# A change to a kernel

A Trainium2 kernel in Tile for eight cores. Each change is traced through the code before it is run; then its result is given, and at the end why.

## The reference

~~~python
import numpy as np
import jax
import jax.numpy as jnp
def _softmax(x, axis=-1):
    return jax.nn.softmax(x, axis=axis)
def _gelu(x):
    return jax.nn.gelu(x, approximate=True)
def _silu(x):
    return jax.nn.silu(x)
def _sigmoid(x):
    return jax.nn.sigmoid(x)
def _layernorm(x, axis=-1, eps=1e-05):
    m = jnp.mean(x, axis=axis, keepdims=True)
    v = jnp.var(x, axis=axis, keepdims=True)
    return (x - m) / jnp.sqrt(v + eps)
def _scatter_add(tgt, idx, src, axis=0):
    return tgt.at[idx].add(src)
def _segment_sum(src, seg, n):
    return jax.ops.segment_sum(src, seg, n)
kernel_name = 'mk_adaln_d1_jaxref_r4_f8030c'
def setup_float32(seed: int=0):
    np.random.seed(seed)
    _w = jnp.asarray
    def _L0_attn_setup():
        import jax, jax.numpy as jnp
        import numpy as np
        BATCH, SEQ, D_MODEL, D_STATE = (4, 1024, 512, 256)
        key = jax.random.key(0)
        kx, kb, kc = jax.random.split(key, 3)
        x = jax.random.normal(kx, (BATCH, SEQ, D_MODEL), dtype=jnp.float32)
        B = jax.random.normal(kb, (D_STATE, D_MODEL), dtype=jnp.float32) * 0.01
        C = jax.random.normal(kc, (D_MODEL, D_STATE), dtype=jnp.float32) * 0.01
        D = jnp.zeros((D_MODEL,), dtype=jnp.float32)
        return {'x': x, 'B': B, 'C': C, 'D': D}
    _L0_attn_in = _L0_attn_setup()
    def _L0_ffn_setup():
        import jax, jax.numpy as jnp
        import numpy as np
        E = 8
        K = 2
        DIM = 512
        INTER = 352
        N_SHARED = 2
        STD = 0.02
        key = jax.random.key(0)
        ks = jax.random.split(key, 9)
        B, S = (2, 512)
        return {'x': jax.random.normal(ks[0], (B, S, DIM), dtype=jnp.float32), 'gate_w': jax.random.normal(ks[1], (E, DIM), dtype=jnp.float32) * STD, 'router_bias': jnp.zeros((E,), dtype=jnp.float32), 'W1': jax.random.normal(ks[2], (E, DIM, INTER), dtype=jnp.float32) * STD, 'W3': jax.random.normal(ks[3], (E, DIM, INTER), dtype=jnp.float32) * STD, 'W2': jax.random.normal(ks[4], (E, INTER, DIM), dtype=jnp.float32) * STD, 'sw1': jax.random.normal(ks[5], (N_SHARED * INTER, DIM), dtype=jnp.float32) * STD, 'sw3': jax.random.normal(ks[6], (N_SHARED * INTER, DIM), dtype=jnp.float32) * STD, 'sw2': jax.random.normal(ks[7], (DIM, N_SHARED * INTER), dtype=jnp.float32) * STD}
    _L0_ffn_in = _L0_ffn_setup()
    _L0_c = _w((lambda *s: np.random.randn(*s).astype(np.float32) * 0.05)(1, 512))
    _L0_wmod = _w((lambda *s: np.random.randn(*s).astype(np.float32) * 0.05)(512, 6 * 512) * 512 ** (-0.5))
    _d = {'L0_attn_x': _L0_attn_in['x'], 'L0_attn_B': _L0_attn_in['B'], 'L0_attn_C': _L0_attn_in['C'], 'L0_attn_D': _L0_attn_in['D'], 'L0_ffn_gate_w': _L0_ffn_in['gate_w'], 'L0_ffn_router_bias': _L0_ffn_in['router_bias'], 'L0_ffn_W1': _L0_ffn_in['W1'], 'L0_ffn_W3': _L0_ffn_in['W3'], 'L0_ffn_W2': _L0_ffn_in['W2'], 'L0_ffn_sw1': _L0_ffn_in['sw1'], 'L0_ffn_sw3': _L0_ffn_in['sw3'], 'L0_ffn_sw2': _L0_ffn_in['sw2'], 'L0_c': _L0_c, 'L0_wmod': _L0_wmod}
    _x0 = _d['L0_attn_x']
    _d['L0_attn_x'] = jax.random.normal(jax.random.fold_in(jax.random.key(0), 1), (1, 2048, 512), dtype=_x0.dtype)
    del _x0
    return _d
def reference_float32(L0_attn_x, L0_attn_B, L0_attn_C, L0_attn_D, L0_ffn_gate_w, L0_ffn_router_bias, L0_ffn_W1, L0_ffn_W3, L0_ffn_W2, L0_ffn_sw1, L0_ffn_sw3, L0_ffn_sw2, L0_c, L0_wmod):
    def _L0_attn_ref(x, B, C, D):
        import jax, jax.numpy as jnp
        import numpy as np
        BATCH, SEQ, D_MODEL, D_STATE = (4, 1024, 512, 256)
        state = jnp.tanh(jnp.einsum('bsd,nd->bsn', x, B))
        return jnp.einsum('bsn,dn->bsd', state, C) + D * x
    def _L0_ffn_ref(x, gate_w, router_bias, W1, W3, W2, sw1, sw3, sw2):
        import jax, jax.numpy as jnp
        import numpy as np
        E = 8
        K = 2
        DIM = 512
        INTER = 352
        N_SHARED = 2
        STD = 0.02
        B, S, D = x.shape
        X = x.reshape(-1, D)
        T = X.shape[0]
        logits = jnp.einsum('td,ed->te', X, gate_w)
        scores = jax.nn.sigmoid(logits)
        sel = scores + router_bias[None, :]
        _, idx = jax.lax.top_k(sel, K)
        w = jnp.take_along_axis(scores, idx, axis=1)
        w = w / jnp.clip(jnp.sum(w, axis=-1, keepdims=True), 1e-12)
        gate_full = jnp.zeros((T, E), dtype=w.dtype).at[jnp.arange(T)[:, None], idx].set(w)
        h1 = jnp.einsum('td,edh->eth', X, W1)
        h3 = jnp.einsum('td,edh->eth', X, W3)
        y = jnp.einsum('eth,ehd->etd', jax.nn.silu(h1) * h3, W2)
        out = jnp.einsum('etd,te->td', y, gate_full)
        shared = jnp.einsum('th,dh->td', jax.nn.silu(jnp.einsum('td,hd->th', X, sw1)) * jnp.einsum('td,hd->th', X, sw3), sw2)
        out = out + shared
        return out.reshape(B, S, D)
    x = L0_attn_x
    mod = (_silu(L0_c) @ L0_wmod).reshape(L0_c.shape[0], 6, 1, -1)
    sa, ca, ga, sb, cb, gb = (mod[:, 0], mod[:, 1], mod[:, 2], mod[:, 3], mod[:, 4], mod[:, 5])
    ga = (2 * (ga >= 0) - 1) * jnp.maximum(jnp.abs(ga), 0.25)
    gb = (2 * (gb >= 0) - 1) * jnp.maximum(jnp.abs(gb), 0.25)
    h = _layernorm(x, axis=-1) * (1 + ca) + sa
    x = x + ga * _L0_attn_ref(h, L0_attn_B, L0_attn_C, L0_attn_D)
    h = _layernorm(x, axis=-1) * (1 + cb) + sb
    x = x + gb * _L0_ffn_ref(h, L0_ffn_gate_w, L0_ffn_router_bias, L0_ffn_W1, L0_ffn_W3, L0_ffn_W2, L0_ffn_sw1, L0_ffn_sw3, L0_ffn_sw2)
    return x
_drawn_inputs = setup_float32
def setup_float32(seed=0):
    import zlib
    import numpy as np
    out = dict(_drawn_inputs(seed))
    spreads = {'L0_attn_D': (0.0, 0.325), 'L0_ffn_router_bias': (0.0, 0.8)}
    factors = {'L0_attn_B': 6.532,
     'L0_attn_C': 6.521,
     'L0_ffn_gate_w': 8.0,
     'L0_ffn_W1': 7.96,
     'L0_ffn_W3': 7.806,
     'L0_ffn_W2': 7.794,
     'L0_ffn_sw1': 3.999,
     'L0_ffn_sw3': 3.911,
     'L0_ffn_sw2': 3.904}
    for name, (base, spread) in spreads.items():
        noise = np.random.default_rng([zlib.crc32(name.encode()), seed]).standard_normal(out[name].shape)
        drawn = base * np.exp(spread * noise) if base else spread * noise
        out[name] = jnp.asarray(drawn.astype(out[name].dtype))
    for name, factor in factors.items():
        out[name] = (out[name] * factor).astype(out[name].dtype)
    return out
def setup_inputs():
    return {k: jnp.asarray(v).astype(jnp.bfloat16) for k, v in setup_float32(0).items()}
def reference(**inputs):
    out = reference_float32(**{k: v.astype(jnp.float32) for k, v in inputs.items()})
    return jax.tree.map(lambda v: v.astype(jnp.bfloat16), out)
~~~

## The kernel

This version passes the check below.

~~~python
from concourse import mybir
import concourse.bass as bass
from concourse.libnrt import PhysicalAddress, get_dma_mask_from_physical, logical_to_physical_core_id
BF = mybir.dt.bfloat16
F32 = mybir.dt.float32
I32 = mybir.dt.int32
ACT = mybir.ActivationFunctionType
ALU = mybir.AluOpType
PE = mybir.EngineType.PE
ENGINES = {PE, mybir.EngineType.Activation, mybir.EngineType.DVE, mybir.EngineType.SP}
G8 = [list(range(8))]
T = 256
D = 512
E = 8
HID = 352
SH = 704
MO = (0, 128, 224)
def input_shard_spec():
    every = ("core_a", "core_b", "hbm")
    return {"L0_attn_x": (None, every, None), "L0_wmod": (None, every)}
def kernel(tc, ins, outs):
    nc = tc.nc
    v, s, g, pe = nc.vector, nc.scalar, nc.gpsimd, nc.tensor
    out = outs[0]
    with (
        tc.sbuf_pool(name="keep", bufs=1) as K,
        tc.sbuf_pool(name="work", bufs=3) as W,
        tc.psum_pool(name="ps", bufs=1) as PS,
        tc.manual_schedule(engines=ENGINES),
    ):
        banks = [PS.tile([128, 512], F32, name=f"bank{i}") for i in range(8)]
        def f2(i):
            return banks[i][:].rearrange("p (i f) -> p i f", i=2)
        def b4(i):
            return banks[i][:].bitcast(BF).rearrange("p (c f) -> p c f", c=4)
        c_sb = K.tile([128, 4], BF, name="c_sb")
        wm = K.tile([128, 4, 384], BF, name="wm")
        x_sb = K.tile([128, 2, D], BF, name="x_sb")
        b_sb = K.tile([128, 2, D], BF, name="b_sb")
        cc_sb = K.tile([128, 4, 256], BF, name="cc_sb")
        d_row = K.tile([4, 128], BF, name="d_row")
        gw_sb = K.tile([8, D], BF, name="gw_sb")
        rb_bc = K.tile([128, E], BF, name="rb_bc")
        sw1 = K.tile([128, 6, D], BF, name="sw1")
        sw3 = K.tile([128, 6, D], BF, name="sw3")
        sw2 = K.tile([128, 4, SH], BF, name="sw2")
        w1 = [K.tile([128, 4, HID], BF, name=f"w1_{e}") for e in range(E)]
        w3 = [K.tile([128, 4, HID], BF, name=f"w3_{e}") for e in range(E)]
        w2 = [K.tile([128, 3, D], BF, name=f"w2_{e}") for e in range(E)]
        ident = K.tile([128, 128], BF, name="ident")
        ones = K.tile([128, 128], BF, name="ones")
        upper = K.tile([128, 128], BF, name="upper")
        iota_r = K.tile([128, 256], BF, name="iota_r")
        iota_c = K.tile([128, 2], F32, name="iota_c")
        mhalf = K.tile([128, 2], F32, name="mhalf")
        warm = K.tile([128, 2], F32, name="warm")
        s.dma_start(out=c_sb[:], in_=ins["L0_c"][0].rearrange("(p k) -> p k", k=4))
        nc.sync.dma_start(out=wm[:], in_=ins["L0_wmod"][:, :].rearrange("(p k) n -> p k n", k=4))
        v.memset(warm[:], 0.0)
        s.activation(warm[:, 0:1], warm[:, 1:2], ACT.Sigmoid)
        nc.sync.dma_start(out=x_sb[:], in_=ins["L0_attn_x"][0].rearrange("(a p) d -> p a d", p=128))
        nc.sync.dma_start(out=b_sb[:], in_=ins["L0_attn_B"][:, :].rearrange("(a p) d -> p a d", p=128))
        nc.sync.dma_start(out=cc_sb[:], in_=ins["L0_attn_C"][:, :].rearrange("(a p) d -> p a d", p=128))
        s.dma_start(out=gw_sb[:], in_=ins["L0_ffn_gate_w"][:, :])
        s.dma_start(out=d_row[:], in_=ins["L0_attn_D"][:].rearrange("(c p) -> c p", p=128))
        s.dma_start(out=rb_bc[:], in_=ins["L0_ffn_router_bias"][:].unsqueeze(0).to_broadcast([128, E]))
        v.memset(ident[:], 0.0)
        g.affine_select(out=ident[:], in_=ident[:], compare_op=ALU.not_equal, fill=1.0, base=0, pattern=[[-1, 128]], channel_multiplier=1)
        v.memset(ones[:], 1.0)
        v.memset(mhalf[:], -0.5)
        g.affine_select(out=upper[:], in_=ones[:], compare_op=ALU.is_gt, fill=0.0, base=0, pattern=[[1, 128]], channel_multiplier=-1)
        g.iota(iota_r[:], pattern=[[1, 256]], base=1, channel_multiplier=0, allow_small_or_imprecise_dtypes=True)
        g.iota(iota_c[:], pattern=[[128, 2]], base=1, channel_multiplier=1, allow_small_or_imprecise_dtypes=True)
        v.memset(banks[0][:], 0.0)
        for e in range(E):
            v.memset(w2[e][0:32, 2, :], 0.0)
        def spin(n):
            for _ in range(n):
                pe.matmul(banks[7][:, 0:128], ones[:], ones[:], start=True, stop=True)
        sg = K.tile([128, 4], F32, name="sg")
        scf = K.tile([128, 4], F32, name="scf")
        sc = K.tile([128, 4, 2], BF, name="sc")
        s.activation(sg[:], c_sb[:], ACT.Sigmoid)
        v.tensor_tensor(scf[:], sg[:], c_sb[:], ALU.mult)
        v.tensor_copy(sc[:, :, 0], scf[:])
        v.tensor_tensor(sc[:, :, 1], scf[:], sc[:, :, 0], ALU.subtract)
        spin(24)
        mp = banks[0][:, 0:6].rearrange("p (q i) -> p q i", i=2)
        for q in range(3):
            for k in range(4):
                pe.matmul(mp[:, q, :], wm[:, k, q * 128:(q + 1) * 128], sc[:, k, :], start=(k == 0), stop=(k == 3))
        mine = K.tile([128, 3], F32, name="mine")
        mods = K.tile([128, 8, 3], F32, name="mods")
        v.tensor_reduce(mine[:], mp[:], mybir.AxisListType.X, ALU.add)
        with tc.collective(replica_groups=G8, shared_outs=[mods[:]], sems=1) as cc:
            (recv,) = cc.sems
            inc = cc.remote_dma_broadcast_einops(mods[:], mine[:], remote_sem=recv, repeat="R p f -> S p R f")
            cc.wait_inc(recv, inc, acquire=[mods[:]])
        st1 = K.tile([128, 2, 6], F32, name="st1")
        mv1 = K.tile([128, 2, 2], F32, name="mv1")
        rs1 = K.tile([128, 2], F32, name="rs1")
        nm1 = K.tile([128, 2], F32, name="nm1")
        xf = K.tile([128, 2, D], F32, name="xf")
        xhi = K.tile([128, 2, D], BF, name="xhi")
        xlo = K.tile([128, 2, D], BF, name="xlo")
        def rstd(js, mv, rs, nm):
            v.tensor_scalar(rs[:, js], mv[:, js, 1], 1e-5, None, ALU.add)
            g.tensor_tensor(rs[:, js], rs[:, js], mhalf[:, js], ALU.pow)
            v.scalar_tensor_tensor(nm[:, js], mv[:, js, 0], -1.0, rs[:, js], ALU.mult, ALU.mult)
        hold = v.bn_stats(st1[:, 0, :], x_sb[:, 0, :])
        v.bn_stats(st1[:, 1, :], x_sb[:, 1, :])
        for j in range(2):
            v.bn_aggr(mv1[:, j, :], st1[:, j, :])
        rstd(slice(0, 2), mv1, rs1, nm1)
        def after(dma, inst):
            tc.add_manual_dep(dma.ins, inst.ins.name, mybir.DependencyInfo(mybir.DependencyClass.Sync, mybir.DependencyReason.DATA), reason="the broadcast first")
        for t, n in ((sw1, "L0_ffn_sw1"), (sw3, "L0_ffn_sw3")):
            q = nc.sync.dma_start(out=t[:, 0:5, :], in_=ins[n][0:640, :].rearrange("(a p) d -> p a d", p=128))
            if t is sw1:
                after(q, hold)
            nc.sync.dma_start(out=t[0:64, 5, :], in_=ins[n][640:704, :])
        nc.sync.dma_start(out=sw2[:], in_=ins["L0_ffn_sw2"][:, :].rearrange("(a p) h -> p a h", p=128))
        for e in range(E):
            nc.sync.dma_start(out=w1[e][:], in_=ins["L0_ffn_W1"][e].rearrange("(c p) h -> p c h", p=128))
            nc.sync.dma_start(out=w3[e][:], in_=ins["L0_ffn_W3"][e].rearrange("(c p) h -> p c h", p=128))
        for e in range(E):
            nc.sync.dma_start(out=w2[e][:, 0:2, :], in_=ins["L0_ffn_W2"][e, 0:256, :].rearrange("(c p) d -> p c d", p=128))
            nc.sync.dma_start(out=w2[e][32:128, 2, :], in_=ins["L0_ffn_W2"][e, 256:352, :])
        def flip(i, src, js=(0, 1)):
            pt = b4(i)
            for j in js:
                for c in range(4):
                    pe.transpose(pt[:, c, j * 128:(j + 1) * 128], src[:, j, c * 128:(c + 1) * 128], ident[:])
            return pt
        bT = K.tile([128, 4, 256], BF, name="bT")
        spin(8)
        s.copy(bT[:], flip(1, b_sb))
        gwT = K.tile([128, 4, E], BF, name="gwT")
        d_f = K.tile([128, 4], F32, name="d_f")
        pt = banks[0][:, 16:64].bitcast(BF)
        for c in range(4):
            pe.transpose(pt[:, c * E:(c + 1) * E], gw_sb[:, c * 128:(c + 1) * 128], ident[0:8, 0:8])
        pe.transpose(pt[:, 32:36], d_row[:], ident[0:4, 0:4])
        v.tensor_copy(gwT[:], pt[:, 0:32].rearrange("p (c e) -> p c e", c=4))
        v.tensor_copy(d_f[:], pt[:, 32:36])
        cT = K.tile([128, 2, D], BF, name="cT")
        pt = banks[2][:].bitcast(BF).rearrange("p (n d) -> p n d", n=2)
        for n in range(2):
            for c in range(4):
                pe.transpose(pt[:, n, c * 128:(c + 1) * 128], cc_sb[:, c, n * 128:(n + 1) * 128], ident[:])
        for j in range(2):
            v.tensor_scalar(xhi[:, j, :], x_sb[:, j, :], mv1[:, j, 0:1], rs1[:, j:j + 1], ALU.subtract, ALU.mult)
            s.activation(xf[:, j, :], x_sb[:, j, :], ACT.Identity, bias=nm1[:, j:j + 1], scale=rs1[:, j:j + 1])
        v.tensor_copy(cT[:], pt)
        xhiT = K.tile([128, 4, T], BF, name="xhiT")
        xloT = K.tile([128, 4, T], BF, name="xloT")
        xcT = K.tile([128, 4, T], BF, name="xcT")
        v.tensor_copy(xhiT[:], flip(3, xhi))
        for j in range(2):
            v.tensor_tensor(xlo[:, j, :], xf[:, j, :], xhi[:, j, :], ALU.subtract)
        dD = K.tile([128, 4, 128], BF, name="dD")
        for c in range(4):
            v.tensor_scalar(dD[:, c, :], ident[:], d_f[:, c:c + 1], None, ALU.mult)
        parts = (xhiT, xcT, xloT)
        pr = f2(5)
        def pre(i):
            for n in range(2):
                for c in range(4):
                    pe.matmul(pr[:, n, :], bT[:, c, n * 128:(n + 1) * 128], parts[i][:, c, :], start=(i == 0 and c == 0 and n == 0), stop=(i == 2 and c == 3), skip_group_check=True)
        def skip(i):
            for j in range(2):
                for c in range(4):
                    pe.matmul(banks[6 + j][:, c * 128:(c + 1) * 128], parts[i][:, c, j * 128:(j + 1) * 128], dD[:, c, :], start=(i == 0 and c == 0), stop=False, skip_group_check=True)
        pre(0)
        m6 = mods[:].rearrange("p r f -> p (r f)").rearrange("p (j c) -> p j c", c=4)
        for c in range(4):
            if c < 3:
                v.tensor_scalar(xcT[:, c, :], xhiT[:, c, :], m6[:, 1, c:c + 1], m6[:, 0, c:c + 1], ALU.mult, ALU.add)
            else:
                s.activation(xcT[:, c, :], xhiT[:, c, :], ACT.Identity, bias=m6[:, 0, c:c + 1], scale=m6[:, 1, c:c + 1])
        s.copy(xloT[:], flip(4, xlo))
        skip(0)
        pre(1)
        pre(2)
        swT = [K.tile([128, 4, SH], BF, name=f"swT{i}") for i in range(2)]
        def turn13(i, c, bk, copy):
            pt = banks[bk][:].bitcast(BF)
            t = (sw1, sw3)[i]
            for a in range(6):
                hp = 128 if a < 5 else 64
                pe.transpose(pt[:, a * 128:a * 128 + hp], t[0:hp, a, c * 128:(c + 1) * 128], ident[0:hp, 0:hp])
            copy(swT[i][:, c, :], pt[:, 0:SH])
        sw2T = K.tile([128, 6, D], BF, name="sw2T")
        def turn2(a, bk, copy):
            pt = banks[bk][:].bitcast(BF).rearrange("p (i d) -> p i d", i=2)
            for i in range(2):
                hp = 128 if a + i < 5 else 64
                for c in range(4):
                    pe.transpose(pt[0:hp, i, c * 128:(c + 1) * 128], sw2[:, c, (a + i) * 128:(a + i) * 128 + hp], ident[:])
            if a < 4:
                copy(sw2T[:, a:a + 2, :], pt)
            else:
                copy(sw2T[:, 4, :], pt[:, 0, :])
                copy(sw2T[0:64, 5, :], pt[0:64, 1, :])
        skip(1)
        skip(2)
        sgn = K.tile([128, 2, 4], F32, name="sgn")
        gab = K.tile([128, 2, 4], F32, name="gab")
        gh = K.tile([128, 2, 2, 4], BF, name="gh")
        v.tensor_scalar(sgn[:], m6[:, 2::3, :], 0.0, 2.0, ALU.is_ge, ALU.mult)
        v.scalar_tensor_tensor(gab[:], m6[:, 2::3, :], -1.0, m6[:, 2::3, :], ALU.mult, ALU.max)
        v.tensor_scalar(gab[:], gab[:], 0.25, None, ALU.max)
        v.scalar_tensor_tensor(gab[:], sgn[:], -1.0, gab[:], ALU.add, ALU.mult)
        v.tensor_copy(gh[:, 0], gab[:])
        v.tensor_tensor(gh[:, 1], gab[:], gh[:, 0], ALU.subtract)
        g_bc = K.tile([128, 2, D], F32, name="g_bc")
        def spread(i, bk):
            for c in range(4):
                for h in range(2):
                    pe.matmul(banks[bk][:, c * 128:(c + 1) * 128], gh[:, h, i, c:c + 1].to_broadcast([128, 128]), ident[:], start=(h == 0), stop=(h == 1))
            s.copy(g_bc[:, i, :], banks[bk][:])
        stf = K.tile([128, 2, T], F32, name="stf")
        shi = K.tile([128, 2, T], BF, name="shi")
        slo = K.tile([128, 2, T], BF, name="slo")
        for n in range(2):
            s.activation(stf[:, n, :], pr[:, n, :], ACT.Tanh)
            v.tensor_copy(shi[:, n, :], stf[:, n, :])
            v.tensor_tensor(slo[:, n, :], stf[:, n, :], shi[:, n, :], ALU.subtract)
        spread(0, 1)
        turn13(0, 0, 2, s.copy)
        turn13(0, 1, 3, v.tensor_copy)
        one_c = K.tile([128, 4], F32, name="one_c")
        gmf = K.tile([128, 4, E], F32, name="gmf")
        gm = K.tile([128, 2, 4, E], BF, name="gm")
        sbp = K.tile([128, 2, 4], BF, name="sbp")
        x1 = K.tile([128, 2, D], F32, name="x1")
        st2 = K.tile([128, 2, 6], F32, name="st2")
        mv2 = K.tile([128, 2, 2], F32, name="mv2")
        rs2 = K.tile([128, 2], F32, name="rs2")
        nm2 = K.tile([128, 2], F32, name="nm2")
        for j in range(2):
            for n in range(2):
                for i, st in enumerate((shi, slo)):
                    pe.matmul(banks[6 + j][:], st[:, n, j * 128:(j + 1) * 128], cT[:, n, :], start=False, stop=(i == 1 and n == 1), skip_group_check=True)
        turn13(0, 2, 4, s.copy)
        turn13(0, 3, 5, s.copy)
        spread(1, 1)
        for c in range(4):
            turn13(1, c, 2 + c, s.copy if c < 3 else v.tensor_copy)
        for j in range(2):
            v.tensor_tensor(x1[:, j, :], banks[6 + j][:], g_bc[:, 0, :], ALU.mult)
            v.tensor_tensor(x1[:, j, :], x1[:, j, :], x_sb[:, j, :], ALU.add)
            v.bn_stats(st2[:, j, :], x1[:, j, :])
            v.bn_aggr(mv2[:, j, :], st2[:, j, :])
            rstd(slice(j, j + 1), mv2, rs2, nm2)
        v.tensor_scalar(one_c[:], m6[:, 4, :], 1.0, None, ALU.add)
        v.tensor_tensor(gmf[:], gwT[:], one_c[:].unsqueeze(2).to_broadcast([128, 4, E]), ALU.mult)
        v.tensor_copy(gm[:, 0], gmf[:])
        v.tensor_tensor(gm[:, 1], gmf[:], gm[:, 0], ALU.subtract)
        v.tensor_copy(sbp[:, 0, :], m6[:, 3, :])
        v.tensor_tensor(sbp[:, 1, :], m6[:, 3, :], sbp[:, 0, :], ALU.subtract)
        x2f, x2hi, x2lo, x2hiT, x2loT = xf, xhi, xlo, xhiT, xloT
        for j in range(2):
            s.activation(x2f[:, j, :], x1[:, j, :], ACT.Identity, bias=nm2[:, j:j + 1], scale=rs2[:, j:j + 1])
            v.tensor_scalar(x2hi[:, j, :], x1[:, j, :], mv2[:, j, 0:1], rs2[:, j:j + 1], ALU.subtract, ALU.mult)
        for j in range(2):
            v.tensor_tensor(x2lo[:, j, :], x2f[:, j, :], x2hi[:, j, :], ALU.subtract)
        turn2(0, 2, s.copy)
        turn2(2, 3, s.copy)
        turn2(4, 4, s.copy)
        h2T = K.tile([128, 4, T], BF, name="h2T")
        pt = flip(5, x2hi)
        for c in range(4):
            if c % 2 == 0:
                v.tensor_scalar(h2T[:, c, :], pt[:, c, :], one_c[:, c:c + 1], m6[:, 3, c:c + 1], ALU.mult, ALU.add)
            else:
                s.activation(h2T[:, c, :], pt[:, c, :], ACT.Identity, bias=m6[:, 3, c:c + 1], scale=one_c[:, c:c + 1])
        v.tensor_copy(x2hiT[:], pt)
        s.copy(x2loT[:], flip(6, x2lo))
        ss = K.tile([128, 6, T], BF, name="ss")
        sls = {}
        def up(a):
            hp = 128 if a < 5 else 64
            p = f2(1 + a)
            for i in range(2):
                for c in range(4):
                    pe.matmul(p[0:hp, i, :], swT[i][:, c, a * 128:a * 128 + hp], h2T[:, c, :], start=(c == 0), stop=(c == 3))
        def up_silu(a):
            hp = 128 if a < 5 else 64
            sls[a] = W.tile([128, T], BF, name="sl")
            s.activation(sls[a][0:hp, :], f2(1 + a)[0:hp, 0, :], ACT.Silu)
        def up_mul(a):
            hp = 128 if a < 5 else 64
            v.tensor_tensor(ss[0:hp, a, :], sls.pop(a)[0:hp, :], f2(1 + a)[0:hp, 1, :], ALU.mult)
        scores = K.tile([128, 2, E], F32, name="scores")
        lg = banks[0][:, 64:64 + 16].rearrange("p (j e) -> p j e", j=2)
        up(0)
        up(1)
        for j in range(2):
            tj = slice(j * 128, (j + 1) * 128)
            ops = []
            for c in range(4):
                ops += [(sbp[:, h, c:c + 1].to_broadcast([128, 128]), gwT[:, c, :]) for h in range(2)]
            for c in range(4):
                ops += [(x2hiT[:, c, tj], gm[:, 0, c, :]), (x2hiT[:, c, tj], gm[:, 1, c, :])]
            for c in range(4):
                ops += [(x2loT[:, c, tj], gm[:, 0, c, :])]
            for q, (l, r) in enumerate(ops):
                pe.matmul(lg[:, j, :], l, r, start=(q == 0), stop=(q == len(ops) - 1))
        s.activation(scores[:], lg, ACT.Sigmoid)
        s.activation(warm[:, 0:1], scores[:, 0, 0:1], ACT.Silu)
        sel = K.tile([128, 2, E], F32, name="sel")
        top = K.tile([128, 2, 8], F32, name="top")
        mask = K.tile([128, 2, E], F32, name="mask")
        maskb = K.tile([128, 2, E], BF, name="maskb")
        gates = K.tile([128, 2, E], F32, name="gates")
        gateb = K.tile([128, 2, E], BF, name="gateb")
        den = K.tile([128, 2], F32, name="den")
        posm = K.tile([128, 2, E], F32, name="posm")
        posb = K.tile([128, 2, E], BF, name="posb")
        v.tensor_tensor(sel[:], scores[:], rb_bc[:].unsqueeze(1).to_broadcast([128, 2, E]), ALU.add)
        for j in range(2):
            v.max(top[:, j, :], sel[:, j, :])
        for j in range(2):
            v.tensor_scalar(mask[:, j, :], sel[:, j, :], top[:, j, 1:2], None, ALU.is_ge)
        v.tensor_copy(maskb[:], mask[:])
        up(2)
        up(3)
        p = banks[0][:, 96:112].rearrange("p (j e) -> p j e", j=2)
        pc = banks[0][:, 128:136]
        for j in range(2):
            pe.matmul(pc, ones[:], maskb[:, j, :], start=(j == 0), stop=(j == 1))
        pe.matmul(p[:, 0, :], upper[:], maskb[:, 0, :], start=True, stop=True)
        pe.matmul(p[:, 1, :], ones[:], maskb[:, 0, :], start=True, stop=False)
        pe.matmul(p[:, 1, :], upper[:], maskb[:, 1, :], start=False, stop=True)
        up_silu(0)
        up_silu(1)
        up_mul(0)
        cnt = K.tile([1, 3, E], I32, name="cnt")
        cntf = K.tile([1, 2, E], F32, name="cntf")
        v.tensor_scalar(cnt[:, 0, :], pc[0:1, :], 1.0, None, ALU.max)
        v.scalar_tensor_tensor(posm[:], p, 1.0, mask[:], ALU.add, ALU.mult)
        for i, lim in enumerate((0.0, 128.0)):
            v.tensor_scalar(cntf[:, i, :], pc[0:1, :], lim, 255.0, ALU.is_gt, ALU.mult)
        v.tensor_scalar(cnt[:, 1:3, :], cntf[:], 1.0, None, ALU.add)
        PT = K.tile([128, 2, E, 256], BF, name="PT")
        def onehot(e):
            for j in range(2):
                v.tensor_scalar(PT[:, j, e, :], iota_r[:], posm[:, j, e:e + 1], None, ALU.is_equal)
        onehot(0)
        up_mul(1)
        for a in (2, 3):
            up_silu(a)
            up_mul(a)
        up(4)
        up(5)
        h2 = K.tile([128, 2, D], BF, name="h2")
        pt = banks[7][:].bitcast(BF).rearrange("p (j d) -> p j d", j=2)
        for j in range(2):
            for c in range(4):
                pe.transpose(pt[:, j, c * 128:(c + 1) * 128], h2T[:, c, j * 128:(j + 1) * 128], ident[:])
        s.copy(h2[:], pt)
        for a in (4, 5):
            up_silu(a)
        onehot(1)
        for a in (4, 5):
            up_mul(a)
        v.tensor_copy(posb[:], posm[:])
        v.tensor_tensor(gates[:], scores[:], mask[:], ALU.mult)
        v.tensor_reduce(den[:], gates[:], mybir.AxisListType.X, ALU.add)
        v.tensor_scalar(den[:], den[:], 1e-12, None, ALU.max)
        v.reciprocal(den[:], den[:])
        for j in range(2):
            v.tensor_scalar(gateb[:, j, :], gates[:, j, :], den[:, j:j + 1], None, ALU.mult)
        _, regs = nc.values_load_multi_w_load_instructions(
            cnt[:].rearrange("o a e -> o (a e)"), engines=(PE,), min_val=1, max_val=256,
            skip_runtime_bounds_check_because="clamped to 1..256 on the Vector engine: a count of 256 tokens, or 1 / 256")
        shp = []
        for i in range(3 * E):
            a = pe.shape_register(i)
            pe.move_shape([a], [[(1, regs[i])]])
            shp.append(a)
        n_sh, y_sh = shp[0:E], (shp[E:2 * E], shp[2 * E:])
        ring = {"l": list(range(7)), "n": 0}
        def nb():
            b = ring["l"][ring["n"] % len(ring["l"])]
            ring["n"] += 1
            return b
        accs = [7, None]
        def shared2(dh):
            for a in range(6):
                hp = 128 if a < 5 else 64
                for t in range(2):
                    pe.matmul(f2(accs[dh])[:, t, :], ss[0:hp, a, t * 128:(t + 1) * 128], sw2T[0:hp, a, dh * 256:dh * 256 + 256], start=(a == 0 and t == 0), stop=False, skip_group_check=True)
        posbc = x2f[:].rearrange("p j d -> p (j d)").bitcast(BF).rearrange("p (e t) -> p e t", e=E)
        S = K.tile([128, 2, E, T], BF, name="S")
        gslot = K.tile([128, E, 2], F32, name="gslot")
        def slots(e2):
            p = f2(nb())
            for i in range(2):
                for j in range(2):
                    pe.matmul(p[:, i, j * 128:(j + 1) * 128], posb[:, j, 2 * e2 + i:2 * e2 + i + 1].to_broadcast([128, 128]), ident[:], start=True, stop=True)
            es = slice(2 * e2, 2 * e2 + 2)
            s.copy(posbc[:, es, :], p)
            for j in range(2):
                v.tensor_scalar(S[:, j, es, :], posbc[:, es, :], iota_c[:, j:j + 1], None, ALU.is_equal)
        se = []
        for t in (sw1, sw3):
            flat = t[:].rearrange("p a d -> p (a d)")
            se += [flat[:, i * 768:(i + 1) * 768].rearrange("p (m n) -> p m n", m=3) for i in range(4)]
        hgs = {}
        def gather(e):
            hg = hgs[e] = W.tile([128, 4, 256], BF, name="hg")
            for c2 in range(2):
                p = f2(nb())
                for i in range(2):
                    c = 2 * c2 + i
                    for j in range(2):
                        pe.matmul(p[:, i, :].shape_from_register(n_sh[e]), h2[:, j, c * 128:(c + 1) * 128], PT[:, j, e, :].shape_from_register(n_sh[e]), start=(j == 0), stop=(j == 1))
                (v.tensor_copy if c2 else s.copy)(hg[:, 2 * c2:2 * c2 + 2, :], p)
        def expand(e):
            hg = hgs[e]
            for m in range(3):
                p = f2(nb())
                for i, w in enumerate((w1, w3)):
                    for c in range(4):
                        pe.matmul(p[:, i, :].shape_from_register(n_sh[e]), w[e][:, c, MO[m]:MO[m] + 128], hg[:, c, :].shape_from_register(n_sh[e]), start=(c == 0), stop=(c == 3))
                sl = W.tile([128, 256], BF, name="sl")
                s.activation(sl[:], p[:, 0, :], ACT.Silu)
                v.tensor_tensor(se[e][:, m, :], sl[:], p[:, 1, :], ALU.mult)
        gather(0)
        gather(1)
        shared2(0)
        onehot(2)
        for e in range(E):
            expand(e)
            if e + 2 < E:
                gather(e + 2)
            if e + 3 < E:
                onehot(e + 3)
            if 1 <= e < 5:
                slots(e - 1)
        pbk = nb()
        p = banks[pbk][:, 0:16].rearrange("p (e j) -> p e j", j=2)
        for e in range(E):
            for j in range(2):
                for i in range(2):
                    pe.matmul(p[:, e, j:j + 1], PT[:, i, e, j * 128:(j + 1) * 128], gateb[:, i, e:e + 1], start=(i == 0), stop=(i == 1))
        v.tensor_copy(gslot[:], p)
        accs[1] = nb()
        shared2(1)
        order = [nb() for _ in range(6)]
        ring["l"], ring["n"] = [b for b in order if b != accs[1]], 0
        ys = {}
        def contract(dh, e):
            ds = slice(dh * 256, dh * 256 + 256)
            y = ys[dh, e] = W.tile([128, 2, 256], BF, name="y", bufs=6)
            p = f2(nb())
            for j in range(2):
                for k in range(3):
                    pe.matmul(p[:, j, :].shape_from_register(y_sh[j][e]), se[e][:, k, j * 128:(j + 1) * 128], w2[e][:, k, ds].shape_from_register(y_sh[j][e]), start=(k == 0), stop=(k == 2))
            s.activation(y[:, 0, :], p[:, 0, :], ACT.Copy, scale=gslot[:, e, 0:1])
            v.tensor_scalar(y[:, 1, :], p[:, 1, :], gslot[:, e, 1:2], None, ALU.mult)
        def combine(dh, e):
            y = ys.pop((dh, e))
            for j in range(2):
                for t in range(2):
                    pe.matmul(f2(accs[dh])[:, t, :].shape_from_register(y_sh[j][e]), S[:, j, e, t * 128:(t + 1) * 128], y[:, j, :].shape_from_register(y_sh[j][e]), start=False, stop=(e == 7 and j == 1), skip_group_check=True)
        def send(dh):
            ds = slice(dh * 256, dh * 256 + 256)
            fin = K.tile([128, 2, 256], BF, name=f"fin{dh}")
            for t in range(2):
                tmp = W.tile([128, 256], F32, name="tmp")
                v.tensor_tensor(tmp[:], f2(accs[dh])[:, t, :], g_bc[:, 1, ds], ALU.mult)
                v.tensor_tensor(fin[:, t, :], tmp[:], x1[:, t, ds], ALU.add)
            rows = out[0, :, ds].rearrange("(r t p) d -> p (r t) d", r=8, p=128)
            got = every[dh]
            for arm in tc.SwitchCoreId([mybir.EngineType.Pool, mybir.EngineType.SP]):
                rank = arm.logical % 8
                phys = [logical_to_physical_core_id(arm.logical - rank + r, arm.node_id_4, trn_type="TRN2") for r in range(8)]
                lanes = [get_dma_mask_from_physical(p, phys[0]) for p in phys]
                if rank:
                    to = PhysicalAddress.from_phys(phys[0], node_id=arm.node_id_4)
                    cc.remote_dma(got[:, rank - 1].rearrange("p t f -> p (t f)"), fin[:].rearrange("p t f -> p (t f)"), remote_sem=cc.sems[dh], pid=to.pnc, routing_id=to.rid, dma_engine_mask=lanes[rank])
                else:
                    if dh == 0:
                        cc.wait_entry_barrier(synchronizes=[got[:]])
                    nc.sync.dma_start(out=rows[:, 0:2, :], in_=fin[:])
                    cc.wait_inc(cc.sems[dh], sum(m.bit_count() for m in lanes[1:]), acquire=[got[:]])
                    nc.sync.dma_start(out=rows[:, 2:16, :], in_=got[:].rearrange("p r t d -> p (r t) d"))
        every = [K.tile([128, 7, 2, 256], BF, name=f"every{dh}") for dh in range(2)]
        cc_cm = tc.collective(replica_groups=G8, shared_outs=[t[:] for t in every], sems=2)
        cc = cc_cm.__enter__()
        steps = [(dh, e) for dh in range(2) for e in range(E)]
        AHEAD = 4
        for st in steps[:AHEAD]:
            contract(*st)
        for i, st in enumerate(steps):
            if i + AHEAD < len(steps):
                contract(*steps[i + AHEAD])
            combine(*st)
            if st[1] == E - 1:
                send(st[0])
        cc_cm.__exit__(None, None, None)
~~~

## The check

Each version is built for the chip and then run in the instruction-level simulator with its race detector on. The run must end, and the outputs must be finite and agree with the reference within bounds. A version can fail by a data race, a semaphore race, a deadlock, NaN or inf, wrong values, a read of memory that it has not written, or a refusal by the build. The simulator fills memory that was never written with NaN and refuses most reads of bytes that still belong to an earlier tile. Tile gives a tile its slot at its first write; tiles of one tag take their slots in the order in which the code first writes them, while other ready work may be reordered; a deadlock over slots is found when the kernel is built.

## Change 1, to the kernel above

~~~diff
--- before.py
+++ after.py
@@ -103,15 +103,16 @@
         xf = K.tile([128, 2, D], F32, name="xf")
         xhi = K.tile([128, 2, D], BF, name="xhi")
         xlo = K.tile([128, 2, D], BF, name="xlo")
-        def rstd(js, mv, rs, nm):
+        def rstd(js, mv, rs):
             v.tensor_scalar(rs[:, js], mv[:, js, 1], 1e-5, None, ALU.add)
             g.tensor_tensor(rs[:, js], rs[:, js], mhalf[:, js], ALU.pow)
+        def shift(js, mv, rs, nm):
             v.scalar_tensor_tensor(nm[:, js], mv[:, js, 0], -1.0, rs[:, js], ALU.mult, ALU.mult)
         hold = v.bn_stats(st1[:, 0, :], x_sb[:, 0, :])
         v.bn_stats(st1[:, 1, :], x_sb[:, 1, :])
         for j in range(2):
             v.bn_aggr(mv1[:, j, :], st1[:, j, :])
-        rstd(slice(0, 2), mv1, rs1, nm1)
+        rstd(slice(0, 2), mv1, rs1)
         def after(dma, inst):
             tc.add_manual_dep(dma.ins, inst.ins.name, mybir.DependencyInfo(mybir.DependencyClass.Sync, mybir.DependencyReason.DATA), reason="the broadcast first")
         for t, n in ((sw1, "L0_ffn_sw1"), (sw3, "L0_ffn_sw3")):
@@ -143,24 +144,39 @@
         pe.transpose(pt[:, 32:36], d_row[:], ident[0:4, 0:4])
         v.tensor_copy(gwT[:], pt[:, 0:32].rearrange("p (c e) -> p c e", c=4))
         v.tensor_copy(d_f[:], pt[:, 32:36])
+        dD = K.tile([128, 4, 128], BF, name="dD")
+        for c in range(4):
+            v.tensor_scalar(dD[:, c, :], ident[:], d_f[:, c:c + 1], None, ALU.mult)
         cT = K.tile([128, 2, D], BF, name="cT")
         pt = banks[2][:].bitcast(BF).rearrange("p (n d) -> p n d", n=2)
         for n in range(2):
             for c in range(4):
                 pe.transpose(pt[:, n, c * 128:(c + 1) * 128], cc_sb[:, c, n * 128:(n + 1) * 128], ident[:])
-        for j in range(2):
-            v.tensor_scalar(xhi[:, j, :], x_sb[:, j, :], mv1[:, j, 0:1], rs1[:, j:j + 1], ALU.subtract, ALU.mult)
-            s.activation(xf[:, j, :], x_sb[:, j, :], ACT.Identity, bias=nm1[:, j:j + 1], scale=rs1[:, j:j + 1])
-        v.tensor_copy(cT[:], pt)
+        cTp = pt
+        shift(slice(0, 2), mv1, rs1, nm1)
         xhiT = K.tile([128, 4, T], BF, name="xhiT")
         xloT = K.tile([128, 4, T], BF, name="xloT")
         xcT = K.tile([128, 4, T], BF, name="xcT")
-        v.tensor_copy(xhiT[:], flip(3, xhi))
-        for j in range(2):
-            v.tensor_tensor(xlo[:, j, :], xf[:, j, :], xhi[:, j, :], ALU.subtract)
-        dD = K.tile([128, 4, 128], BF, name="dD")
-        for c in range(4):
-            v.tensor_scalar(dD[:, c, :], ident[:], d_f[:, c:c + 1], None, ALU.mult)
+        def flip2(dst, src, bks):
+            pts = []
+            for h, bk in enumerate(bks):
+                pt = b4(bk)
+                for j in range(2):
+                    for c in (2 * h, 2 * h + 1):
+                        pe.transpose(pt[:, c, j * 128:(j + 1) * 128], src[:, j, c * 128:(c + 1) * 128], ident[:])
+                pts.append(pt)
+            return pts
+        def evict2(dst, pts):
+            v.tensor_copy(dst[:, 0:2, :], pts[0][:, 0:2, :])
+            s.copy(dst[:, 2:4, :], pts[1][:, 2:4, :])
+        for j in range(2):
+            v.tensor_scalar(xhi[:, j, :], x_sb[:, j, :], mv1[:, j, 0:1], rs1[:, j:j + 1], ALU.subtract, ALU.mult)
+            s.activation(xf[:, j, :], x_sb[:, j, :], ACT.Identity, bias=nm1[:, j:j + 1], scale=rs1[:, j:j + 1])
+        spin(6)
+        evict2(xhiT, flip2(xhiT, xhi, (3, 4)))
+        g.tensor_tensor(xlo[:, 0, :], xf[:, 0, :], xhi[:, 0, :], ALU.subtract)
+        v.tensor_tensor(xlo[:, 1, :], xf[:, 1, :], xhi[:, 1, :], ALU.subtract)
+        s.copy(cT[:], cTp)
         parts = (xhiT, xcT, xloT)
         pr = f2(5)
         def pre(i):
@@ -178,8 +194,8 @@
                 v.tensor_scalar(xcT[:, c, :], xhiT[:, c, :], m6[:, 1, c:c + 1], m6[:, 0, c:c + 1], ALU.mult, ALU.add)
             else:
                 s.activation(xcT[:, c, :], xhiT[:, c, :], ACT.Identity, bias=m6[:, 0, c:c + 1], scale=m6[:, 1, c:c + 1])
-        s.copy(xloT[:], flip(4, xlo))
         skip(0)
+        evict2(xloT, flip2(xloT, xlo, (2, 3)))
         pre(1)
         pre(2)
         swT = [K.tile([128, 4, SH], BF, name=f"swT{i}") for i in range(2)]
@@ -228,74 +244,81 @@
             v.tensor_tensor(slo[:, n, :], stf[:, n, :], shi[:, n, :], ALU.subtract)
         spread(0, 1)
         turn13(0, 0, 2, s.copy)
-        turn13(0, 1, 3, v.tensor_copy)
         one_c = K.tile([128, 4], F32, name="one_c")
         gmf = K.tile([128, 4, E], F32, name="gmf")
         gm = K.tile([128, 2, 4, E], BF, name="gm")
         sbp = K.tile([128, 2, 4], BF, name="sbp")
-        x1 = K.tile([128, 2, D], F32, name="x1")
-        st2 = K.tile([128, 2, 6], F32, name="st2")
-        mv2 = K.tile([128, 2, 2], F32, name="mv2")
-        rs2 = K.tile([128, 2], F32, name="rs2")
-        nm2 = K.tile([128, 2], F32, name="nm2")
-        for j in range(2):
-            for n in range(2):
-                for i, st in enumerate((shi, slo)):
-                    pe.matmul(banks[6 + j][:], st[:, n, j * 128:(j + 1) * 128], cT[:, n, :], start=False, stop=(i == 1 and n == 1), skip_group_check=True)
-        turn13(0, 2, 4, s.copy)
-        turn13(0, 3, 5, s.copy)
-        spread(1, 1)
-        for c in range(4):
-            turn13(1, c, 2 + c, s.copy if c < 3 else v.tensor_copy)
-        for j in range(2):
-            v.tensor_tensor(x1[:, j, :], banks[6 + j][:], g_bc[:, 0, :], ALU.mult)
-            v.tensor_tensor(x1[:, j, :], x1[:, j, :], x_sb[:, j, :], ALU.add)
-            v.bn_stats(st2[:, j, :], x1[:, j, :])
-            v.bn_aggr(mv2[:, j, :], st2[:, j, :])
-            rstd(slice(j, j + 1), mv2, rs2, nm2)
         v.tensor_scalar(one_c[:], m6[:, 4, :], 1.0, None, ALU.add)
         v.tensor_tensor(gmf[:], gwT[:], one_c[:].unsqueeze(2).to_broadcast([128, 4, E]), ALU.mult)
         v.tensor_copy(gm[:, 0], gmf[:])
         v.tensor_tensor(gm[:, 1], gmf[:], gm[:, 0], ALU.subtract)
         v.tensor_copy(sbp[:, 0, :], m6[:, 3, :])
         v.tensor_tensor(sbp[:, 1, :], m6[:, 3, :], sbp[:, 0, :], ALU.subtract)
+        x1 = K.tile([128, 2, D], F32, name="x1")
+        st2 = K.tile([128, 2, 6], F32, name="st2")
+        mv2 = K.tile([128, 2, 2], F32, name="mv2")
+        rs2 = K.tile([128, 2], F32, name="rs2")
+        nm2 = K.tile([128, 2], F32, name="nm2")
+        for j in range(2):
+            for n in range(2):
+                for i, st in enumerate((shi, slo)):
+                    pe.matmul(banks[6 + j][:], st[:, n, j * 128:(j + 1) * 128], cT[:, n, :], start=False, stop=(i == 1 and n == 1), skip_group_check=True)
+        turn13(0, 1, 3, s.copy)
+        turn13(0, 2, 4, s.copy)
+        turn13(0, 3, 5, s.copy)
+        spread(1, 1)
         x2f, x2hi, x2lo, x2hiT, x2loT = xf, xhi, xlo, xhiT, xloT
-        for j in range(2):
+        def residual(j):
+            v.tensor_tensor(x1[:, j, :], banks[6 + j][:], g_bc[:, 0, :], ALU.mult)
+            v.tensor_tensor(x1[:, j, :], x1[:, j, :], x_sb[:, j, :], ALU.add)
+        def moments(j):
+            v.bn_stats(st2[:, j, :], x1[:, j, :])
+            v.bn_aggr(mv2[:, j, :], st2[:, j, :])
+            rstd(slice(j, j + 1), mv2, rs2)
+        def high(j):
+            shift(slice(j, j + 1), mv2, rs2, nm2)
+            v.tensor_scalar(x2hi[:, j, :], x1[:, j, :], mv2[:, j, 0:1], rs2[:, j:j + 1], ALU.subtract, ALU.mult)
             s.activation(x2f[:, j, :], x1[:, j, :], ACT.Identity, bias=nm2[:, j:j + 1], scale=rs2[:, j:j + 1])
-            v.tensor_scalar(x2hi[:, j, :], x1[:, j, :], mv2[:, j, 0:1], rs2[:, j:j + 1], ALU.subtract, ALU.mult)
-        for j in range(2):
-            v.tensor_tensor(x2lo[:, j, :], x2f[:, j, :], x2hi[:, j, :], ALU.subtract)
-        turn2(0, 2, s.copy)
-        turn2(2, 3, s.copy)
-        turn2(4, 4, s.copy)
+        residual(0)
+        moments(0)
+        residual(1)
+        turn13(1, 0, 2, s.copy)
+        turn13(1, 1, 3, s.copy)
+        high(0)
+        moments(1)
+        turn13(1, 2, 4, s.copy)
+        turn13(1, 3, 5, s.copy)
+        g.tensor_tensor(x2lo[:, 0, :], x2f[:, 0, :], x2hi[:, 0, :], ALU.subtract)
+        high(1)
+        v.tensor_tensor(x2lo[:, 1, :], x2f[:, 1, :], x2hi[:, 1, :], ALU.subtract)
         h2T = K.tile([128, 4, T], BF, name="h2T")
-        pt = flip(5, x2hi)
+        pts = flip2(x2hiT, x2hi, (5, 6))
         for c in range(4):
-            if c % 2 == 0:
-                v.tensor_scalar(h2T[:, c, :], pt[:, c, :], one_c[:, c:c + 1], m6[:, 3, c:c + 1], ALU.mult, ALU.add)
+            if c < 2:
+                v.tensor_scalar(h2T[:, c, :], pts[0][:, c, :], one_c[:, c:c + 1], m6[:, 3, c:c + 1], ALU.mult, ALU.add)
             else:
-                s.activation(h2T[:, c, :], pt[:, c, :], ACT.Identity, bias=m6[:, 3, c:c + 1], scale=one_c[:, c:c + 1])
-        v.tensor_copy(x2hiT[:], pt)
-        s.copy(x2loT[:], flip(6, x2lo))
+                s.activation(h2T[:, c, :], pts[1][:, c, :], ACT.Identity, bias=m6[:, 3, c:c + 1], scale=one_c[:, c:c + 1])
+        evict2(x2hiT, pts)
+        evict2(x2loT, flip2(x2loT, x2lo, (7, 1)))
         ss = K.tile([128, 6, T], BF, name="ss")
         sls = {}
+        UP = (2, 3, 4, 5, 6, 1)
         def up(a):
             hp = 128 if a < 5 else 64
-            p = f2(1 + a)
+            p = f2(UP[a])
             for i in range(2):
                 for c in range(4):
                     pe.matmul(p[0:hp, i, :], swT[i][:, c, a * 128:a * 128 + hp], h2T[:, c, :], start=(c == 0), stop=(c == 3))
         def up_silu(a):
             hp = 128 if a < 5 else 64
             sls[a] = W.tile([128, T], BF, name="sl")
-            s.activation(sls[a][0:hp, :], f2(1 + a)[0:hp, 0, :], ACT.Silu)
+            s.activation(sls[a][0:hp, :], f2(UP[a])[0:hp, 0, :], ACT.Silu)
         def up_mul(a):
             hp = 128 if a < 5 else 64
-            v.tensor_tensor(ss[0:hp, a, :], sls.pop(a)[0:hp, :], f2(1 + a)[0:hp, 1, :], ALU.mult)
+            v.tensor_tensor(ss[0:hp, a, :], sls.pop(a)[0:hp, :], f2(UP[a])[0:hp, 1, :], ALU.mult)
         scores = K.tile([128, 2, E], F32, name="scores")
         lg = banks[0][:, 64:64 + 16].rearrange("p (j e) -> p j e", j=2)
         up(0)
-        up(1)
         for j in range(2):
             tj = slice(j * 128, (j + 1) * 128)
             ops = []
@@ -324,8 +347,8 @@
         for j in range(2):
             v.tensor_scalar(mask[:, j, :], sel[:, j, :], top[:, j, 1:2], None, ALU.is_ge)
         v.tensor_copy(maskb[:], mask[:])
+        up(1)
         up(2)
-        up(3)
         p = banks[0][:, 96:112].rearrange("p (j e) -> p j e", j=2)
         pc = banks[0][:, 128:136]
         for j in range(2):
@@ -336,7 +359,9 @@
         up_silu(0)
         up_silu(1)
         up_mul(0)
-        cnt = K.tile([1, 3, E], I32, name="cnt")
+        counts = K.tile([1, 3 * E + 1], I32, name="counts")
+        cnt = counts[:, 0:3 * E].rearrange("o (a e) -> o a e", e=E)
+        v.memset(counts[:, 3 * E:], 1)
         cntf = K.tile([1, 2, E], F32, name="cntf")
         v.tensor_scalar(cnt[:, 0, :], pc[0:1, :], 1.0, None, ALU.max)
         v.scalar_tensor_tensor(posm[:], p, 1.0, mask[:], ALU.add, ALU.mult)
@@ -352,6 +377,7 @@
         for a in (2, 3):
             up_silu(a)
             up_mul(a)
+        up(3)
         up(4)
         up(5)
         h2 = K.tile([128, 2, D], BF, name="h2")
@@ -363,6 +389,9 @@
         for a in (4, 5):
             up_silu(a)
         onehot(1)
+        turn2(0, 2, s.copy)
+        turn2(2, 3, s.copy)
+        turn2(4, 4, s.copy)
         for a in (4, 5):
             up_mul(a)
         v.tensor_copy(posb[:], posm[:])
@@ -373,15 +402,13 @@
         for j in range(2):
             v.tensor_scalar(gateb[:, j, :], gates[:, j, :], den[:, j:j + 1], None, ALU.mult)
         _, regs = nc.values_load_multi_w_load_instructions(
-            cnt[:].rearrange("o a e -> o (a e)"), engines=(PE,), min_val=1, max_val=256,
+            counts[:], engines=(PE,), min_val=1, max_val=256,
             skip_runtime_bounds_check_because="clamped to 1..256 on the Vector engine: a count of 256 tokens, or 1 / 256")
-        shp = []
-        for i in range(3 * E):
-            a = pe.shape_register(i)
-            pe.move_shape([a], [[(1, regs[i])]])
-            shp.append(a)
-        n_sh, y_sh = shp[0:E], (shp[E:2 * E], shp[2 * E:])
-        ring = {"l": list(range(7)), "n": 0}
+        n_sh, y_sh = {}, ({}, {})
+        def extent(to, e, i):
+            to[e] = pe.shape_register(i * E + e)
+            pe.move_shape([to[e]], [[(regs[3 * E], regs[i * E + e])]])
+        ring = {"l": [5, 6, 0, 1, 2, 3, 4], "n": 0}
         def nb():
             b = ring["l"][ring["n"] % len(ring["l"])]
             ring["n"] += 1
@@ -403,13 +430,14 @@
             es = slice(2 * e2, 2 * e2 + 2)
             s.copy(posbc[:, es, :], p)
             for j in range(2):
-                v.tensor_scalar(S[:, j, es, :], posbc[:, es, :], iota_c[:, j:j + 1], None, ALU.is_equal)
+                g.tensor_scalar(S[:, j, es, :], posbc[:, es, :], iota_c[:, j:j + 1], None, ALU.is_equal)
         se = []
         for t in (sw1, sw3):
             flat = t[:].rearrange("p a d -> p (a d)")
             se += [flat[:, i * 768:(i + 1) * 768].rearrange("p (m n) -> p m n", m=3) for i in range(4)]
         hgs = {}
         def gather(e):
+            extent(n_sh, e, 0)
             hg = hgs[e] = W.tile([128, 4, 256], BF, name="hg")
             for c2 in range(2):
                 p = f2(nb())
@@ -420,6 +448,8 @@
                 (v.tensor_copy if c2 else s.copy)(hg[:, 2 * c2:2 * c2 + 2, :], p)
         def expand(e):
             hg = hgs[e]
+            for j in range(2):
+                extent(y_sh[j], e, 1 + j)
             for m in range(3):
                 p = f2(nb())
                 for i, w in enumerate((w1, w3)):
@@ -430,10 +460,11 @@
                 v.tensor_tensor(se[e][:, m, :], sl[:], p[:, 1, :], ALU.mult)
         gather(0)
         gather(1)
-        shared2(0)
         onehot(2)
         for e in range(E):
             expand(e)
+            if e == 0:
+                shared2(0)
             if e + 2 < E:
                 gather(e + 2)
             if e + 3 < E:
@@ -459,8 +490,11 @@
             for j in range(2):
                 for k in range(3):
                     pe.matmul(p[:, j, :].shape_from_register(y_sh[j][e]), se[e][:, k, j * 128:(j + 1) * 128], w2[e][:, k, ds].shape_from_register(y_sh[j][e]), start=(k == 0), stop=(k == 2))
-            s.activation(y[:, 0, :], p[:, 0, :], ACT.Copy, scale=gslot[:, e, 0:1])
-            v.tensor_scalar(y[:, 1, :], p[:, 1, :], gslot[:, e, 1:2], None, ALU.mult)
+            for j in range(2):
+                if e % 2:
+                    v.tensor_scalar(y[:, j, :], p[:, j, :], gslot[:, e, j:j + 1], None, ALU.mult)
+                else:
+                    s.activation(y[:, j, :], p[:, j, :], ACT.Copy, scale=gslot[:, e, j:j + 1])
         def combine(dh, e):
             y = ys.pop((dh, e))
             for j in range(2):
~~~

### Trace

1. Hunks in order.
 - `rstd` is split into `rstd` and `shift` (tiles rs, nm).
 - `dD` moves up; the `cT` copy moves to ScalarE, bank 2; `flip2`/`evict2` use banks 3, 4; `spin(6)` writes bank 7; half of `xlo` goes to GpSimd.
 - The `xlo` flip moves after `skip(0)`, to banks 2, 3.
 - The second layernorm becomes `residual`, `moments`, `high`; `turn13` copies are reordered over banks 2 to 5; x2 flips use banks 5, 6 and 7, 1; `turn2` leaves here. `UP = (2, 3, 4, 5, 6, 1)` replaces `1 + a`, and the early `up(1)` goes.
 - After `maskb`: `up(1)`, `up(2)`; `up(3)` goes from there.
 - `cnt` becomes a view of `counts` [1, 25], with slot 24 set to 1.
 - `up(3)` is added ahead of `up(4)`; `turn2` lands after `onehot(1)`, banks 2 to 4.
 - 25 registers are loaded; `extent` sets shapes late; the ring becomes [5,6,0,1,2,3,4].
 - `S` is built on GpSimd; `shared2(0)` follows `expand(0)`; `contract` picks its engine by e.

2. `shift` reads rs after `g.tensor_tensor(... ALU.pow)`. In the first norm, `rstd(slice(0, 2), mv1, rs1)` precedes `shift(slice(0, 2), mv1, rs1, nm1)`, and the activations that use `nm1` come after it. In the second, `moments(0)` precedes `high(0)` and `moments(1)` precedes `high(1)`. Every rs and nm column has its writer first. Tile makes the waits between GpSimd and VectorE, since these are tracked tiles.

3. Is bank 2 overwritten before `cT` is copied? `s.copy(cT[:], cTp)` is written before `evict2(xloT, flip2(xloT, xlo, (2, 3)))`, so the later transposes carry a write-after-read dependency on that copy. `cTp = pt` also keeps the view while `pt` is rebound inside `flip2`, where it is local anyway. `dD` needs `d_f` and `ident`, both written above it.

4. `flip2` halves: h=0 writes c 0, 1 of the first bank, h=1 writes c 2, 3 of the second. `evict2` reads `pts[0][:, 0:2, :]` and `pts[1][:, 2:4, :]`, exactly those. The h2T loop takes `pts[0]` for c<2 and `pts[1]` otherwise. No unwritten column is read.

5. Bank 7 carries `spin(6)` with start=True. `skip(0)` begins its accumulation there only afterwards, with start at c == 0, so no open sum is cleared. Banks 6 and 7 are then read by `residual(0)` and `residual(1)`, which precede the flips to (5, 6) and (7, 1). Bank 1 was emptied by `spread(1, 1)`'s copy.

6. GpSimd operands: `xf`, `xhi`, `xlo`, `posbc`, `S`, `iota_c` are all SBUF. The Trainium skill's PSUM page bars GpSimd from PSUM, and none of these lies there. The bytes of `posbc` alias x2f; the last x2f readers (the x2lo subtractions) come before in the code and share a tracked tile.

7. Does each `up(a)` still precede its reader? The calls have to be run in the new text order, since each `up_silu(a)` reads `f2(UP[a])` and the dependency goes to whatever write of that bank came earlier.
 - `up(0)` writes bank 2, before the router matmuls.
 - after `maskb`: `up(1)` to bank 3, `up(2)` to bank 4.
 - `up_silu(0)`, `up_silu(1)`, `up_mul(0)`, then `onehot(0)`, `up_mul(1)`: banks 2 and 3, both written.
 - `for a in (2, 3): up_silu(a); up_mul(a)`: a=2 reads bank 4, written. a=3 reads bank 5, `UP[3] = 5`.
 - only then `up(3)`, `up(4)`, `up(5)`: banks 5, 6, 1.
 - `up_silu(4)`, `up_silu(5)` and their muls: banks 6 and 1, written.
 So the read for a=3 stands ahead of its own matmuls. Previously `up(3)` stood right after `up(2)`, before the loop.

8. Could another line rescue a=3? `up_silu(3)` and `up_mul(3)` occur once each; the second loops cover (4, 5) only, and `sls.pop(3)` has already run. With ScalarE, VectorE and PE in `manual_schedule`, and a tracked bank, the later `up(3)` is a write after those reads and waits for them. No reordering can put it first. This is ordered, so it is not a race.

9. What does bank 5 hold at that read? The latest writer of its first 1024 bytes is `flip2(x2hiT, x2hi, (5, 6))`: c 0 and 1, 2 × 256 bf16 = 512 bf16 = 1024 bytes, i.e. float32 columns 0 to 255, which is `f2(5)[:, 0, :]`. Columns 256 to 511 hold the rest of `turn13(1, 3, 5)` (704 bf16 = 352 words, so words 256 to 351), then old `pr` sums from word 352 on. All bytes are written, and the bank tile lives for the whole kernel with `bufs=1`, so neither a never-written read nor an earlier tile's bytes arises.

10. Is that data finite? A float32 made from two bf16 takes sign and exponent from the high one, and those are finite normalised activations or weights; the `pr` sums are finite. So Silu and the product are finite: `ss[:, 3, :]` becomes silu(of roughly x2hi) times sw3 weights or old B projections, in place of the hidden units 384 to 511.

11. Size: `ss` feeds `shared2(0)` and `shared2(1)` for a=3, 128 of 704 hidden units. h1 and h3 each have spread near 0.08·√512 ≈ 1.8, sw2 about 0.078, so the lost share of the shared output is near 2·0.078·√128 ≈ 1.7. `gb` has magnitude at least 0.25, so errors near 0.4 reach an output of order one, across nearly all elements.

12. Remaining places. `turn2` on banks 2 to 4 follows the readers of a=0, 1, 2; `sw2T` is written before `shared2`. `counts` slot 24 is memset, slots 0 to 23 are written through `cnt`, so all 25 loads have data; the step register holds 1. `extent(n_sh, e, 0)` precedes `expand(e)`, and the y shapes precede `contract`; indices 0 to 23 stay distinct. Ring starts 5, 6: bank 5 gets `gather(0)` after `up(3)`, whose result nobody reads; bank 7 stays out of the ring. Whether the builder takes a register as the step of `move_shape` is not shown by any line; the verdict does not lean on it.

13. Weighing: the a=3 read ahead of `up(3)` is certain on every schedule, finite and large. The forecast is wrong values; a build refusal over the register step is the lesser possibility.

Verdict before the run: it gives wrong values (chance of passing: 3 in 100).

### Result

The version gave wrong values.

~~~text
AssertionError: relative error 1.012149e-01 > 2e-2
assert 0.10121494783199915 < 0.02
~~~

## Trying a fix

Step 7 found it: `up_silu(3)` and `up_mul(3)` read bank 5 before `up(3)`, giving relative error 1.012149e-01 against 2e-2. The repair must write those sums before those reads; moving `up(3)` just above `for a in (2, 3):` leaves the TensorE order of the change intact.

~~~diff
--- before.py
+++ after.py
@@ -375,8 +375,8 @@
         onehot(0)
         up_mul(1)
+        up(3)
         for a in (2, 3):
             up_silu(a)
             up_mul(a)
-        up(3)
         up(4)
         up(5)
~~~

With `up(3)` above the loop, both reads of bank 5 depend on its matmuls, so `ss[:, 3, :]` gets its own hidden units. No TensorE line stands between the old and new place, and `h2T` and the bank's earlier readers are written above, so no cycle over banks or slots arises. The build and the run already reached the comparison, which bears out the register step. The remaining risk is a second, smaller numerical fault hidden under the 0.101. Chance of passing: 93 in 100.

The patched version passed the check.

The run confirms that the early reads of bank 5 were what broke the bound, and that no further fault keeps the outputs outside it; the patched version was not run on a chip. The patch cures the fault and gives up nothing of the change: `up(3)` keeps its place in TensorE's order, after the `p` matmuls and before `up(4)`. No other `up` call stands after its readers.

## Why change 1 failed

A read gets what the latest write above it in the text left, and Tile makes a later write of the same bytes wait for that read. So the order of `up(3)` and the loop `for a in (2, 3):` fixes the values on every schedule. Before the change `up(3)` stood right after `up(2)`, ahead of the loop, which protected these reads. By the code a chip would compute the same wrong result (not run).

The trace in hindsight. The forecast was right. Step 7 decided it by running the `up` calls in text order, and step 8 ruled out a rescue or a race.

Step 11 is false in "reach an output of order one". The routed part dominates: h1 and h3 spread about 0.16·√512 ≈ 3.6 and 3.5. Their gated product, through W2 at 0.156·√352 ≈ 2.9, with two gates near one half and `gb` at 0.25, gives an output rms of roughly 4 to 5. An error of 0.44 over that is about 0.1, which fits the size measured; over one it would be 0.4.

Step 12's "whose result nobody reads" is too strong: `gather(0)` writes only the first `n_sh[0]` columns of each half of bank 5 and its `s.copy` reads all 256, so below a count of 256 the leftover `up(3)` columns enter the unused tail of `hg`; `ss` never gets them.

To carry over. When calls that fill a reused PSUM bank are moved, run the calls in text order and check that each reader's own fill precedes it; where the bank is kept for the whole kernel and earlier work has written the bytes, an early read gets that old data, here finite, with no report of unwritten memory.
